# A change to a kernel

A Trainium2 kernel in raw Bass. Each change is traced through the code before it is run; then its result is given, and at the end why.

## The inputs

From the reference program:

~~~python
kernel_name = 'mk_adj_preln_d4_adj_r2_2c6823'
~~~

The reference program's inputs, by name, type and shape:

~~~text
x: float32 [4096, 256]
adj: float32 [4096, 4096]
L0_gnn_weightr: float32 [256, 256]
L0_gnn_weightd: float32 [256, 256]
L0_gnn_bias: float32 [256]
L1_gnn_W: float32 [256, 256]
L1_gnn_b: float32 [256]
L2_gnn_W: float32 [256, 256]
L2_gnn_b: float32 [256]
L3_gnn_W: float32 [256, 256]
L3_gnn_b: float32 [256]
~~~

## The kernel

This version passes the check below.

~~~python
import concourse.bass as bass
from concourse import mybir
from contextlib import ExitStack
P = 128
N = 4096
C = 256
T = N // P
KT = C // P
CHUNK = 512
CT = CHUNK // P
NCH = N // CHUNK
STREAMED = 3
STAGES = 3
BURST = 7
LENGTHS = (8, 10, 12, 14, 14, 14, 20, 21, 28, 28)
H_BOUND = C ** 0.5
G_SCALE = 2.0 ** 15 / H_BOUND
H_SCALE = 2.0 ** 10
LN_EPS = 1e-5
LEAK = 0.01
F32 = mybir.dt.float32
F16 = mybir.dt.float16
F8 = mybir.dt.float8e4
I32 = mybir.dt.int32
ALU = mybir.AluOpType
ACT = mybir.ActivationFunctionType
AX = mybir.AxisListType
def plan_partials():
    halves = [(ch, 0) for ch in range(STREAMED, NCH)] + [(ch, 1) for ch in reversed(range(STREAMED, NCH))]
    units = [(ch, c, n) for (ch, c), n in zip(halves[-len(LENGTHS):], LENGTHS)]
    bursts, u, at = [], 0, 0
    for j in range(T):
        there = 2 * (j // 2) + 2
        steps = []
        while len(steps) < BURST and u < len(units) and at < min(units[u][2], there):
            steps.append((u, at))
            at += 1
        if u < len(units) and at == units[u][2]:
            u, at = u + 1, 0
        bursts.append(steps)
    assert u == len(units)
    return units, bursts
def build(nc, x_in, adj, wr, wd, b0, w1t, b1, w2t, b2, w3, b3, out):
    ctx = ExitStack()
    with ctx:
        def sb(name, shape, dt):
            return ctx.enter_context(nc.sbuf_tensor(name, shape, dt))
        def sem(name):
            return ctx.enter_context(nc.semaphore(name))
        x_dram = nc.dram_tensor("x_between_layers", (N, C), F32, kind="Internal").ap()
        g_dram = nc.dram_tensor("g_next", (NCH, P, CT * 2 * C), F16, kind="Internal").ap()
        units, bursts = plan_partials()
        first_left = {(ch, c): n for ch, c, n in units}
        partial_dram = nc.dram_tensor("partial_sums", (len(units), P, CHUNK), F32, kind="Internal").ap()
        a8 = sb("a8", [P, T, N], F8)
        g = sb("g", [P, T, 2, C], F16)
        arena = sb("arena", [P, 4 * (N // 2)], F32)
        stage = arena[:, 0:STAGES * (N // 2)].rearrange("p (s n) -> p s n", s=STAGES)
        def part(first, words):
            return arena[:, first:first + words]
        CW = CT * C
        pooledT = part(0, 2 * CW).rearrange("p (b k n) -> p b k n", b=2, k=KT)
        pooled_parts = part(0, 2 * CW).bitcast(F16).rearrange("p (b s k n) -> p b s k n", b=2, s=2, k=KT)
        x = part(2 * CW, 2 * CW).rearrange("p (b t c) -> p b t c", b=2, t=CT)
        update = part(4 * CW, CW).rearrange("p (t c) -> p t c", t=CT)
        gfull = part(5 * CW, CW).rearrange("p (t c) -> p t c", t=CT)
        g_out = part(6 * CW, CW).bitcast(F16).rearrange("p (t s c) -> p t s c", t=CT, s=2)
        w_raw = part(4 * CW, 3 * KT * C).rearrange("p (l k n) -> p l k n", l=3, k=KT)
        partial_out = part(6 * CW, CW).rearrange("p (b n) -> p b n", b=2)
        partial_in = part(7 * CW, CW).rearrange("p (k n) -> p k n", k=KT)
        w_in_raw = part(7 * CW, 2 * KT * C).rearrange("p (w k n) -> p w k n", w=2, k=KT)
        diag = part(7 * CW, CW // 2).bitcast(F16).rearrange("p (b t n) -> p b t n", b=2, t=CT)
        odd_diag = part(7 * CW + CW // 2, CT * P).rearrange("p (t n) -> p t n", t=CT)
        slots = sb("slots", [P, 6, KT, C], F32)
        y0 = slots[:, 0]
        x_pairs = slots[:, 1:3]
        w_in = slots[:, 3:5].rearrange("p w k n -> p (w k n)").bitcast(F16) \
            .rearrange("p (w s k n) -> p w s k n", w=2, s=2, k=KT)
        hT = slots[:, 5].rearrange("p a c -> p (a c)").bitcast(F16) \
            .rearrange("p (s k b n) -> p s k b n", s=2, k=KT, b=2)
        w_proj = slots[:, 0:4].rearrange("p l k n -> p (l k n)").bitcast(F16) \
            .rearrange("p (l s k n) -> p l s k n", l=4, s=2, k=KT)
        bias = slots[:, 4:6].rearrange("p s a c -> p (s a) c")
        ident = sb("ident", [P, P], F32)
        rowsum = sb("rowsum", [P, T, 2], F32)
        deg1 = sb("deg1", [P, T], F32)
        deg = sb("deg", [P, T], F32)
        deg_bits = sb("deg_bits", [P, T], I32)
        deg_odd = sb("deg_odd", [P, T], F32)
        deg_even = sb("deg_even", [P, T], F32)
        dinv1 = sb("dinv1", [P, T], F32)
        dinv = sb("dinv", [P, T], F32)
        out_scale = sb("out_scale", [P, 4, T], F32)
        g_scale = sb("g_scale", [P, 4, T], F32)
        wmax_part = sb("wmax_part", [P, 1], F32)
        wmax = sb("wmax", [P, 2], F32)
        maxes_part = sb("maxes_part", [P, 4], F32)
        maxes = sb("maxes", [P, 4], F32)
        w_unit = sb("w_unit", [P, 2, 3], F32)
        pooled_unit = sb("pooled_unit", [P, 2], F32)
        stats = sb("stats", [P, CT, 6], F32)
        mv = sb("mv", [P, CT, 2], F32)
        radicand = sb("radicand", [P, CT], F32)
        root = sb("root", [P, CT], F32)
        y0_scale = sb("y0_scale", [P, 2], F32)
        ln_scale = sb("ln_scale", [P, CT], F32)
        ln_bias = sb("ln_bias", [P, CT], F32)
        newton_a = sb("newton_a", [P, T], F32)
        newton_b = sb("newton_b", [P, T], F32)
        bank = [ctx.enter_context(nc.psum_tensor(f"bank{k}", [P, CHUNK], F32)) for k in range(8)]
        def acc(ch):
            k = 2 * ((ch + 1) % 2)
            return bank[k], bank[k + 1]
        def acc_streamed(ch):
            return bank[2 * ch], bank[2 * ch + 1]
        def y_of(ch, q):
            return bank[4 + 2 * ((ch + 1) % 2) + q // 2][:, (q % 2) * C:(q % 2 + 1) * C]
        partial_bank, input_bank = bank[6], bank[7]
        w_in_loaded = sem("w_in_loaded")
        bias_in = sem("bias_in")
        proj_in = sem("proj_in")
        x_pair_in = [sem("x_pair_in0"), sem("x_pair_in1")]
        stage_in = [sem(f"stage_in{s}") for s in range(STAGES)]
        partial_copied = sem("partial_copied")
        partial_stored = [sem("partial_stored0"), sem("partial_stored1")]
        partial_loaded = sem("partial_loaded")
        partial_added = sem("partial_added")
        partial_summed = sem("partial_summed")
        x_in_sb = [sem("x_in_sb0"), sem("x_in_sb1")]
        x_stored = [sem("x_stored0"), sem("x_stored1")]
        g_spilled = sem("g_spilled")
        g_in = [sem(f"g_in{k}") for k in range(NCH)]
        ident_made = sem("ident_made")
        wmax_part_made = sem("wmax_part_made")
        wmax_made = sem("wmax_made")
        diag_added = sem("diag_added")
        a8_made = sem("a8_made")
        streamed = sem("streamed")
        h_made = sem("h_made")
        hT_done = sem("hT_done")
        hT_copied = sem("hT_copied")
        hT_low = sem("hT_low")
        w_in_made = sem("w_in_made")
        y0_done = sem("y0_done")
        g0_made = sem("g0_made")
        maxes_part_made = sem("maxes_part_made")
        maxes_made = sem("maxes_made")
        pooled_unit_made = sem("pooled_unit_made")
        w_proj_made = sem("w_proj_made")
        acc_done = sem("acc_done")
        group_used = sem("group_used")
        diag_patched = sem("diag_patched")
        pooled_made = sem("pooled_made")
        pooled_hi = sem("pooled_hi")
        pooled_lo = sem("pooled_lo")
        last_y_done = sem("last_y_done")
        last_x_made = sem("last_x_made")
        y_done = sem("y_done")
        y_read = sem("y_read")
        tanh_in = sem("tanh_in")
        tanh_done = sem("tanh_done")
        gfull_made = sem("gfull_made")
        ln_made = sem("ln_made")
        hi_made = sem("hi_made")
        g_made = sem("g_made")
        x_made = sem("x_made")
        odd_made = sem("odd_made")
        odd_diag_made = sem("odd_diag_made")
        diag_made = sem("diag_made")
        waits_past = sem("waits_past")
        dve_step = sem("dve_step")
        pool_step = sem("pool_step")
        block = ctx.enter_context(nc.Block())
        x_in_pairs = x_in.rearrange("(i b p) c -> i p b c", p=P, b=2)
        def chunks_of(a):
            return a.rearrange("(n t p) c -> n p t c", p=P, t=CT)
        def partials_up_to(ch):
            return sum(1 for uch, _, _ in units if uch <= ch)
        copied_behind = {j: [] for j in range(T)}
        for j, steps in enumerate(bursts):
            for u, at in steps:
                if at == units[u][2] - 1:
                    copied_behind[min(j + 3, T - 1)].append(u)
        def buffer_of(ch):
            return ch % 2 if ch < NCH - 1 else 0
        def wait_past(eng, sem_, value):
            eng.wait_ge(sem_, value)
            if not isinstance(value, int):
                eng.sem_inc(waits_past, 1)
        @block.sync
        def _(sp):
            sp.dma_start(x_pairs[:, 0], x_in_pairs[0]).then_inc(x_pair_in[0], 16)
            def load_blocks(m, blocks, first):
                for k in range(2 * blocks):
                    if not (first and k < STAGES):
                        sp.wait_ge(a8_made, m * 6 + (k + 1 - STAGES))
                    sp.dma_start(stage[:, k % STAGES, :],
                                 adj[bass.ds((m * 3 + k // 2) * P, P), (k % 2) * (N // 2):(k % 2 + 1) * (N // 2)]) \
                        .then_inc(stage_in[k % STAGES], 16)
                    if first and k == 0:
                        for i, w in enumerate((wr, wd)):
                            sp.dma_start(w_in_raw[:, i], w.rearrange("(k p) n -> p k n", p=P)).then_inc(w_in_loaded, 16)
                    if first and k == 1:
                        sp.dma_start(x_pairs[:, 1], x_in_pairs[1]).then_inc(x_pair_in[1], 16)
            load_blocks(0, 3, True)
            with nc.sync.Fori(1, T // 3) as m:
                load_blocks(m, 3, False)
            load_blocks(T // 3, T % 3, False)
            sp.wait_ge(a8_made, 2 * T)
            for k, w in enumerate((w1t, w2t, w3)):
                sp.dma_start(w_raw[:, k], w.rearrange("(k p) n -> p k n", p=P)).then_inc(proj_in, 16)
            for b in range(2):
                sp.dma_start(x[:, b], chunks_of(x_in)[b]).then_inc(x_in_sb[b], 16)
            sp.wait_ge(y0_done, T // 2)
            for l, b in enumerate((b0, b1, b2, b3)):
                sp.dma_start(bias[:, l, :], b.rearrange("(a c) -> a c", a=1).to_broadcast([P, C])) \
                    .then_inc(bias_in, 16)
            def after_chunk(layer, ch, b, src, src_ch):
                n = ch + layer * NCH
                sp.wait_ge(x_made, n + 1)
                sp.dma_start(chunks_of(x_dram if layer < 3 else out)[ch], x[:, b]).then_inc(x_stored[b], 16)
                if layer < 3:
                    sp.wait_ge(g_made, n + 1)
                    g_flat = g_out.rearrange("p t s c -> p (t s c)")
                    if isinstance(ch, int) and ch == NCH - 1:
                        sp.wait_ge(acc_done, (layer + 1) * NCH - STREAMED)
                        sp.dma_start(g[:, ch * CT:].rearrange("p t s c -> p (t s c)"), g_flat).then_inc(g_in[ch], 16)
                    else:
                        sp.dma_start(g_dram[ch], g_flat).then_inc(g_spilled, 16)
                if src is not None:
                    sp.wait_ge(x_stored[b], (ch - b) * 8 + (16 + layer * (NCH // 2) * 16))
                    sp.dma_start(x[:, b], chunks_of(src)[src_ch]).then_inc(x_in_sb[b], 16)
            for ch in range(NCH):
                after_chunk(0, ch, ch % 2, x_in if ch < NCH - 2 else x_dram, (ch + 2) % NCH)
            for layer in range(1, 4):
                src = x_dram
                with nc.sync.Fori(0, NCH // 2 - 1) as pair:
                    for b in range(2):
                        after_chunk(layer, pair * 2 + b, b, src, pair * 2 + (b + 2))
                for b in range(2 if layer < 3 else 1):
                    after_chunk(layer, NCH - 2 + b, b, x_dram if layer < 3 else None, b)
            for q in range(CT):
                sp.wait_ge(last_x_made, q + 1)
                sp.dma_start(chunks_of(out)[NCH - 1, :, q, :], x[:, 1, q, :]).then_inc(x_stored[1], 16)
            sp.wait_ge(x_stored[0], 16 * 4 * (NCH // 2))
            sp.wait_ge(x_stored[1], 16 * (4 * (NCH // 2) + CT - 1))
        @block.gpsimd
        def _(pool):
            pool.memset(ident[:, :], 0.0).then_inc(pool_step, 1)
            pool.wait_ge(pool_step, 1)
            pool.affine_select(out=ident[:, :], in_=ident[:, :], compare_op=ALU.not_equal, fill=1.0,
                               base=0, pattern=[[-1, P]], channel_multiplier=1).then_inc(ident_made, 1)
            pool.wait_ge(wmax_part_made, 1)
            pool.partition_all_reduce(wmax[:, 0:1], wmax_part[:, 0:1], P,
                                      bass.bass_isa.ReduceOp.max).then_inc(wmax_made, 1)
            pool.wait_ge(ident_made, 1)
            for j in range(T):
                pool.wait_ge(a8_made, 2 * j + 2)
                at = a8[:, j, j * P:(j + 1) * P]
                pool.tensor_tensor(at, at, ident[:, :], ALU.add, saturate=False).then_inc(diag_added, 1)
                if j == T - 1:
                    pool.wait_ge(maxes_part_made, 2)
                    pool.partition_all_reduce(maxes[:, :], maxes_part[:, :], P, bass.bass_isa.ReduceOp.max) \
                        .then_inc(maxes_made, 1)
                for u in copied_behind[j]:
                    pool.wait_ge(partial_copied, u + 1)
                    pool.dma_start(partial_dram[u], partial_out[:, u % 2, :]).then_inc(partial_stored[u % 2], 16)
            def load_partials(ch):
                for u, (uch, c, _) in enumerate(units):
                    if uch == ch:
                        pool.wait_ge(partial_stored[u % 2], 16 * (u // 2 + 1))
                        pool.dma_start(partial_in[:, c, :], partial_dram[u]).then_inc(partial_loaded, 16)
            def add_partials(ch):
                pool.wait_ge(partial_loaded, 16 * partials_up_to(ch))
                pool.wait_ge(pooled_made, 2 * (ch + 1))
                for c in range(KT):
                    if (ch, c) in first_left:
                        at = pooledT[:, buffer_of(ch), c, :]
                        pool.tensor_tensor(at, at, partial_in[:, c, :], ALU.add).then_inc(partial_added, 1)
                if ch + 1 < NCH:
                    pool.wait_ge(partial_added, partials_up_to(ch))
                    load_partials(ch + 1)
            def patch_diagonal(layer, ch):
                if layer == 0 and ch < STREAMED:
                    pool.wait_ge(streamed, T)
                else:
                    pool.wait_ge(acc_done, layer * NCH + ch + 1 - STREAMED)
                if layer == 2:
                    pool.tensor_tensor(odd_diag[:, :, :], ident.rearrange("p (a n) -> p a n", a=1).to_broadcast([P, CT, P]),
                                       deg_odd[:, ch * CT:(ch + 1) * CT].rearrange("p (t a) -> p t a", a=1)
                                       .to_broadcast([P, CT, P]), ALU.mult).then_inc(odd_diag_made, 1)
                    pool.wait_ge(odd_diag_made, ch + 1)
                for q in range(CT):
                    at = a8[:, ch * CT + q, (ch * CT + q) * P:(ch * CT + q + 1) * P]
                    last = pool.tensor_tensor(at, at, odd_diag[:, q, :] if layer == 2 else ident[:, :],
                                              ALU.subtract if layer == 0 else ALU.add, saturate=False)
                    if layer == 2 and q == CT - 1:
                        last.then_inc(diag_patched, 1)
                        pool.wait_ge(diag_patched, 2 * NCH + ch + 1)
                        return
                last.then_inc(diag_patched, 1)
            def bring_back(layer, k):
                group = g[:, k * CT:(k + 1) * CT].rearrange("p t s c -> p (t s c)")
                pool.wait_ge(group_used, layer * (NCH - 1) + k + 1)
                pool.wait_ge(g_spilled, 16 * (layer * (NCH - 1) + k + 1))
                pool.dma_start(group, g_dram[k]).then_inc(g_in[k], 16)
            load_partials(STREAMED)
            pool.wait_ge(odd_made, 1)
            for layer in range(3):
                for ch in range(NCH - 1):
                    if layer == 0 and ch >= STREAMED:
                        add_partials(ch)
                    patch_diagonal(layer, ch)
                for k in range(NCH - 1):
                    if layer == 0 and k == NCH - 3:
                        add_partials(NCH - 1)
                    bring_back(layer, k)
                patch_diagonal(layer, NCH - 1)
        @block.tensor
        def _(pe):
            def transpose_h(i):
                pe.wait_ge(h_made, i + 1)
                for k in range(KT):
                    for b in range(2):
                        last = nc.tensor.transpose(input_bank[:, (k * 2 + b) * P:(k * 2 + b + 1) * P],
                                                   x_pairs[:, i % 2, b, k * P:(k + 1) * P], ident[:, :])
                last.then_inc(hT_done, 1)
            def input_product(i):
                pe.wait_ge(hT_low, i + 1)
                for b in range(2):
                    for k in range(KT):
                        for h, w in ((0, 0), (0, 1), (1, 0)):
                            last = nc.tensor.matmul(input_bank[:, b * C:(b + 1) * C], hT[:, h, k, b, :],
                                                    w_in[:, i // (T // 4), w, k, :],
                                                    start=(k == 0 and h + w == 0), stop=(k == KT - 1 and h == 1))
                last.then_inc(y0_done, 1)
            def pool_half(bank_, ch, c, j, first, last):
                for s in range(2):
                    done = nc.tensor.matmul(bank_[:, :], g[:, j, s, c * P:(c + 1) * P],
                                            a8[:, j, ch * CHUNK:(ch + 1) * CHUNK],
                                            start=(first and s == 0), stop=(last and s == 1))
                return done
            def pool_block(banks, ch, j, last_block=True):
                for c in range(KT):
                    done = pool_half(banks[c], ch, c, j, j == 0, last_block and j == T - 1)
                return done
            def partial_burst(steps):
                for u, j in steps:
                    ch, c, n = units[u]
                    if j == 0 and u > 0:
                        pe.wait_ge(partial_copied, u)
                    done = pool_half(partial_bank, ch, c, j, j == 0, j == n - 1)
                    if j == n - 1:
                        done.then_inc(partial_summed, 1)
            pe.wait_ge(ident_made, 1)
            transpose_h(0)
            pe.wait_ge(w_in_made, 1)
            input_product(0)
            for i in range(T // 2):
                pe.wait_ge(g0_made, i + 1)
                if i + 1 < T // 2:
                    transpose_h(i + 1)
                for b in range(2):
                    j = 2 * i + b
                    pe.wait_ge(diag_added, j + 1)
                    for ch in range(STREAMED):
                        last = pool_block(acc_streamed(ch), ch, j)
                    last.then_inc(streamed, 1)
                    partial_burst(bursts[j])
                    if b == 0 and i + 1 < T // 2:
                        input_product(i + 1)
            def early(ch):
                return min(first_left.get((ch, c), 0) for c in range(KT)) + 10
            def pool_chunk(layer, ch, n, before, diagonal):
                if layer is not None:
                    wait_past(pe, diag_patched, (layer - 1) * NCH + (ch + 1))
                last_of_layer = ch == NCH - 1
                done, groups = None, 0
                for j in range(T):
                    if layer is not None and j % CT == 0:
                        wait_past(pe, g_in[j // CT], layer * 16)
                    if layer is None:
                        for c in range(KT):
                            first = first_left.get((ch, c), 0)
                            if j >= first:
                                done = pool_half(acc(ch)[c], ch, c, j, j == first, j == T - 1)
                    else:
                        done = pool_block(acc(ch), ch, j, last_block=not diagonal)
                    passed = (j + 1) // CT
                    if last_of_layer and done is not None and groups < passed < NCH and not diagonal:
                        done.then_inc(group_used, passed - groups)
                        groups = passed
                    for at, step in before:
                        if j == at:
                            step()
                if diagonal:
                    for q in range(CT):
                        for c in range(KT):
                            for s in range(2):
                                done = nc.tensor.matmul(
                                    acc(ch)[c][:, q * P:(q + 1) * P],
                                    g[:, ch * CT + q, s, c * P:(c + 1) * P], diag[:, ch % 2, q, :],
                                    start=False, stop=(q == CT - 1 and s == 1))
                done.then_inc(acc_done, 1)
            def project_tile(y, q, k, parity, weights):
                for p, w in ((0, 0), (0, 1), (1, 0)):
                    done = nc.tensor.matmul(y, pooled_parts[:, parity, p, k, q * P:(q + 1) * P], weights[:, w, k, :],
                                            start=(k == 0 and p + w == 0), stop=(k == KT - 1 and p == 1))
                return done
            def project(ch, n, weights):
                pe.wait_ge(pooled_lo, n * 2 - (2 * NCH - 4))
                pe.wait_ge(y_read, n - 1)
                for q in range(CT):
                    for k in range(KT):
                        done = project_tile(y_of(ch, q), q, k, ch % 2, weights)
                done.then_inc(y_done, 1)
            def untranspose(ch):
                pe.wait_ge(pooled_made, ch * 2 + 2)
                if ch >= STREAMED:
                    pe.wait_ge(partial_added, partials_up_to(ch))
                if ch == 0:
                    pe.wait_ge(partial_copied, len(units))
                if ch == 1:
                    pe.wait_ge(pooled_made, 2 * STREAMED)
                if ch >= 2:
                    pe.wait_ge(y_read, ch - 1)
                for q in range(CT):
                    for k in range(KT):
                        done = nc.tensor.transpose(y_of(ch, q)[:, k * P:(k + 1) * P],
                                                   pooledT[:, buffer_of(ch), k, q * P:(q + 1) * P], ident[:, :])
                done.then_inc(y_done, 1)
            for ch in range(STREAMED, NCH):
                if ch == STREAMED:
                    pe.wait_ge(pooled_made, 2)
                    before = [(2, lambda: untranspose(0)), (8, lambda: untranspose(1)),
                              (16, lambda: untranspose(2))]
                    pool_chunk(None, ch, None, before, False)
                else:
                    pool_chunk(None, ch, ch, [(early(ch), lambda: untranspose(ch - 1))], False)
            def pool_layer(layer, diagonal):
                for ch in range(NCH):
                    n = layer * NCH + ch
                    w = w_proj[:, layer - 1] if ch == 0 else w_proj[:, layer]
                    before = [(3 if ch > 0 else 6, lambda: project(ch - 1, n - 1, w))]
                    if diagonal:
                        before.append((T - 1, lambda: pe.wait_ge(diag_made, ch + 1)))
                    pool_chunk(layer, ch, n, before, diagonal)
            pe.wait_ge(w_proj_made, 1)
            with nc.tensor.Fori(1, 3) as layer:
                pool_layer(layer, False)
            pool_layer(3, True)
            pe.wait_ge(y_read, 4 * NCH - 1)
            pe.wait_ge(pooled_lo, 2 * 3 * NCH + 1)
            for q in range(CT):
                project_tile(bank[4 + q][:, 0:C], q, 0, (NCH - 1) % 2, w_proj[:, 3])
            pe.wait_ge(pooled_lo, 2 * 3 * NCH + 2)
            for q in range(CT):
                done = project_tile(bank[4 + q][:, 0:C], q, 1, (NCH - 1) % 2, w_proj[:, 3])
                done.then_inc(last_y_done, 1)
        @block.scalar
        def _(act):
            def convert(j):
                for h in range(2):
                    k = 2 * j + h
                    act.wait_ge(stage_in[k % STAGES], 16 * (k // STAGES + 1))
                    nc.scalar.activation(a8[:, j, h * (N // 2):(h + 1) * (N // 2)], stage[:, k % STAGES, :],
                                         ACT.Copy, accum_out=rowsum[:, j, h:h + 1], saturate=False) \
                        .then_inc(a8_made, 1)
            def copy_hT(i):
                act.wait_ge(hT_done, i + 1)
                if i > 0:
                    act.wait_ge(y0_done, i)
                nc.scalar.activation(hT[:, 0].rearrange("p k b n -> p (k b n)"), input_bank[:, :], ACT.Relu) \
                    .then_inc(hT_copied, 1)
                if i + 2 < T // 2:
                    act.dma_start(x_pairs[:, i % 2], x_in_pairs[i + 2]).then_inc(x_pair_in[i % 2], 16)
            for j in range(T):
                convert(j)
                if j == 0:
                    copy_hT(0)
                for u in copied_behind[j]:
                    act.wait_ge(partial_summed, u + 1)
                    if u >= 2:
                        act.wait_ge(partial_stored[u % 2], 16 * (u // 2))
                    nc.scalar.copy(partial_out[:, u % 2, :], partial_bank[:, :]).then_inc(partial_copied, 1)
                if j % 2 == 0 and j > 0:
                    copy_hT(j // 2)
            act.wait_ge(streamed, T)
            for ch in range(STREAMED):
                if ch == 2:
                    act.wait_ge(y_done, 1)
                for c in range(KT):
                    nc.scalar.copy(pooledT[:, ch % 2, c, :], acc_streamed(ch)[c][:, :]).then_inc(pooled_made, 1)
            def copy_pooled(ch):
                act.wait_ge(acc_done, ch - (STREAMED - 1))
                act.wait_ge(y_done, ch if ch == NCH - 1 else ch - 1)
                for c in range(KT):
                    nc.scalar.copy(pooledT[:, buffer_of(ch), c, :], acc(ch)[c][:, :]).then_inc(pooled_made, 1)
            def pooled_high(parity, n, src=None):
                act.wait_ge(y_done, n - 1)
                for c in range(KT):
                    nc.scalar.activation(pooled_parts[:, parity, 0, c, :], src[c] if src else acc(parity)[c][:, :],
                                         ACT.Copy, scale=pooled_unit[:, 1:2]).then_inc(pooled_hi, 1)
            def g_hi(layer, n):
                if layer == 3:
                    return
                if layer == 2:
                    act.wait_ge(tanh_in, n - (2 * NCH - 1))
                    nc.scalar.activation(update[:, :, :], update[:, :, :], ACT.Tanh).then_inc(tanh_done, 1)
                if layer == 0 and n < NCH - 1:
                    act.wait_ge(ln_made, n + 1)
                    for q in range(CT):
                        last = nc.scalar.activation(gfull[:, q, :], x[:, n % 2, q, :], ACT.Relu,
                                                    bias=ln_bias[:, q:q + 1], scale=ln_scale[:, q:q + 1])
                    last.then_inc(gfull_made, 1)
                act.wait_ge(gfull_made, n + 1)
                if layer > 0 or not isinstance(n, int) or n > 0:
                    act.wait_ge(g_spilled, n * 16 - layer * 16)
                nc.scalar.activation(g_out[:, :, 0, :], gfull[:, :, :], ACT.Relu).then_inc(hi_made, 1)
            for b in range(2):
                act.wait_ge(partial_stored[b], 16 * ((len(units) + 1 - b) // 2))
            copied_after = {0: 3, 1: 4, 2: 5, 4: 6, 5: 7}
            for ch in range(NCH):
                if ch == NCH - 2:
                    act.wait_ge(pooled_unit_made, 1)
                    act.wait_ge(partial_added, len(units))
                    pooled_high((NCH - 1) % 2, NCH - 1, [pooledT[:, buffer_of(NCH - 1), c, :] for c in range(KT)])
                g_hi(0, ch)
                if ch in copied_after:
                    copy_pooled(copied_after[ch])
            for layer in range(1, 4):
                if layer < 3:
                    act.wait_ge(g_in[NCH - 1], 16 * layer)
                with nc.scalar.Fori(0, NCH // 2) as pair:
                    for b in range(2):
                        n = pair * 2 + (layer * NCH + b)
                        act.wait_ge(acc_done, n - (STREAMED - 1))
                        pooled_high(b, n)
                        g_hi(layer, n)
        @block.vector
        def _(dve):
            class Steps:
                def __init__(self):
                    self.base, self.taken = 0, 0
                def after(self, ins, before_norm=False):
                    ins.then_inc(dve_step, 1)
                    self.taken += 1
                    if before_norm:
                        wait_past(dve, dve_step, self.base + self.taken)
                    else:
                        dve.wait_ge(dve_step, self.base + self.taken)
                def loop(self, start, stop, body, per_pass):
                    total = self.base + self.taken
                    with nc.vector.Fori(start, stop) as i:
                        self.base = (i - start) * per_pass + total
                        self.taken = 0
                        body(i)
                        assert self.taken == per_pass, (self.taken, per_pass)
                    self.base = 0
                    self.taken = total + per_pass * (stop - start)
            st = Steps()
            after = st.after
            V = nc.vector
            def rsqrt(dst, src, a, b):
                after(V.tensor_scalar(a.bitcast(I32), src.bitcast(I32), 1, None, ALU.logical_shift_right))
                after(V.tensor_scalar(dst.bitcast(I32), a.bitcast(I32), -1.0, float(0x5f3759df),
                                      ALU.mult, ALU.add))
                for _ in range(3):
                    after(V.tensor_tensor(a, dst, dst, ALU.mult))
                    after(V.scalar_tensor_tensor(b, a, -0.5, src, ALU.mult, ALU.mult))
                    after(V.scalar_tensor_tensor(dst, b, 1.5, dst, ALU.add, ALU.mult))
            RSQRT_STEPS = 11
            def norm_stats(tiles, n, var_out, factor=1.0):
                for q in range(n):
                    last = V.bn_stats(stats[:, q, :], tiles[:, q, :])
                after(last, before_norm=True)
                for q in range(n):
                    last = V.bn_aggr(mv[:, q, :], stats[:, q, :])
                after(last)
                after(V.tensor_scalar(var_out, mv[:, 0:n, 1], LN_EPS, factor, ALU.add, ALU.mult))
            def pair_step(i, parity, norm, weigh):
                if norm:
                    tiles = x_pairs[:, parity]
                    wait_past(dve, x_pair_in[parity], (i - parity) * 8 + 16)
                    norm_stats(tiles, 2, radicand[:, 2:4], H_SCALE ** -2)
                if weigh:
                    dve.wait_ge(hT_copied, i)
                    V.scalar_tensor_tensor(hT[:, 1].rearrange("p k b n -> p (k b n)"), input_bank[:, :], 0.0,
                                           hT[:, 0].rearrange("p k b n -> p (k b n)"), ALU.max, ALU.subtract) \
                        .then_inc(hT_low, 1)
                if weigh:
                    cols = bass.ds((i - 1) * 2, 2)
                    dve.wait_ge(a8_made, i * 4)
                    after(V.scalar_tensor_tensor(radicand[:, 0:2], rowsum[:, cols, 0], 1.0, rowsum[:, cols, 1],
                                                 ALU.add, ALU.add))
                    V.tensor_copy(deg1[:, cols], radicand[:, 0:2])
                used = slice(0 if weigh else 2, 4 if norm else 2)
                rsqrt(root[:, used], radicand[:, used], newton_a[:, used], newton_b[:, used])
                if norm:
                    for b in range(2):
                        last = V.tensor_scalar(tiles[:, b, :], tiles[:, b, :], mv[:, b, 0:1],
                                               root[:, 2 + b:3 + b], ALU.subtract, ALU.mult)
                    last.then_inc(h_made, 1)
                if weigh:
                    V.tensor_copy(dinv1[:, cols], root[:, 0:2])
                    after(V.tensor_scalar(y0_scale[:, :], root[:, 0:2], 2.0 / C / H_SCALE, None, ALU.mult))
                    dve.wait_ge(y0_done, i)
                    for b in range(2):
                        last = V.tensor_scalar(y0[:, b, :], input_bank[:, b * C:(b + 1) * C],
                                               y0_scale[:, b:b + 1], None, ALU.mult)
                    after(last)
                    pair = g[:, cols]
                    after(V.tensor_copy(pair[:, :, 0, :], y0[:, :, :]))
                    V.tensor_tensor(pair[:, :, 1, :], y0[:, :, :], pair[:, :, 0, :], ALU.subtract) \
                        .then_inc(g0_made, 1)
                    dve.wait_ge(g0_made, i)
            pair_step(0, 0, True, False)
            dve.wait_ge(w_in_loaded, 16 * 2)
            V.tensor_reduce(wmax_part[:, 0:1], w_in_raw.rearrange("p w k n -> p (w k n)"), AX.X, ALU.max,
                            apply_absolute_value=True).then_inc(wmax_part_made, 1)
            dve.wait_ge(wmax_made, 1)
            after(V.tensor_scalar(wmax[:, 0:1], wmax[:, 0:1], C * 2.0 ** -15, 1e-30, ALU.mult, ALU.max))
            after(V.reciprocal(wmax[:, 1:2], wmax[:, 0:1]))
            after(V.tensor_scalar(wmax[:, 1:2], wmax[:, 1:2], C / 2, None, ALU.mult))
            after(V.tensor_scalar(w_in[:, :, 0], w_in_raw[:, :], wmax[:, 1:2], None, ALU.mult))
            V.scalar_tensor_tensor(w_in[:, :, 1], w_in_raw[:, :], wmax[:, 1:2], w_in[:, :, 0],
                                   ALU.mult, ALU.subtract).then_inc(w_in_made, 1)
            dve.wait_ge(h_made, 1)
            pair_step(1, 1, True, True)
            st.loop(1, T // 4, lambda m: [pair_step(m * 2 + b, b, True, True) for b in range(2)],
                    2 * (3 + 1 + RSQRT_STEPS + 3))
            pair_step(T // 2, 0, False, True)
            after(V.tensor_scalar(deg[:, :], deg1[:, :], -1.0, 1.0, ALU.add, ALU.max))
            V.tensor_reduce(maxes_part[:, 3:4], deg[:, :], AX.X, ALU.max).then_inc(maxes_part_made, 1)
            dve.wait_ge(proj_in, 16 * 3)
            V.tensor_reduce(maxes_part[:, 0:3], w_raw.rearrange("p l k n -> p l (k n)"), AX.X, ALU.max,
                            apply_absolute_value=True).then_inc(maxes_part_made, 1)
            V.tensor_scalar(out_scale[:, 0, :], dinv1[:, :], wmax[:, 0:1], None, ALU.mult)
            rsqrt(dinv[:, :], deg[:, :], newton_a[:, :], newton_b[:, :])
            V.tensor_scalar(out_scale[:, 1, :], dinv[:, :], 1.0 / G_SCALE, None, ALU.mult)
            V.tensor_scalar(out_scale[:, 2, :], dinv1[:, :], 1.0 / G_SCALE, None, ALU.mult)
            after(V.reciprocal(newton_a[:, :], deg[:, :]))
            V.tensor_scalar(out_scale[:, 3, :], newton_a[:, :], 1.0 / G_SCALE, None, ALU.mult)
            V.tensor_scalar(g_scale[:, 1, :], dinv[:, :], G_SCALE, None, ALU.mult)
            V.tensor_scalar(g_scale[:, 2, :], dinv1[:, :], G_SCALE, None, ALU.mult)
            V.memset(g_scale[:, 3, :], G_SCALE)
            after(V.tensor_copy(deg_bits[:, :], deg[:, :]))
            after(V.tensor_scalar(deg_bits[:, :], deg_bits[:, :], 1, None, ALU.bitwise_and))
            V.tensor_copy(deg_odd[:, :], deg_bits[:, :]).then_inc(odd_made, 1)
            dve.wait_ge(odd_made, 1)
            after(V.tensor_tensor(deg_even[:, :], deg[:, :], deg_odd[:, :], ALU.subtract))
            after(V.memset(w_proj[:, 0], 0.0))
            for k in range(KT):
                V.tensor_copy(w_proj[:, 0, 0, k, k * P:(k + 1) * P], ident[:, :])
            dve.wait_ge(maxes_made, 1)
            V.tensor_scalar(w_unit[:, 0, :], maxes[:, 0:3], 2.0 ** -14, 1e-30, ALU.mult, ALU.max)
            after(V.tensor_scalar(pooled_unit[:, 0:1], maxes[:, 3:4], 1.0, 2.0, ALU.add, ALU.mult))
            V.reciprocal(pooled_unit[:, 1:2], pooled_unit[:, 0:1]).then_inc(pooled_unit_made, 1)
            after(V.reciprocal(w_unit[:, 1, :], w_unit[:, 0, :]))
            for l in range(3):
                V.tensor_scalar(out_scale[:, l + 1, :], out_scale[:, l + 1, :], w_unit[:, 0, l:l + 1],
                                pooled_unit[:, 0:1], ALU.mult, ALU.mult)
                last = V.tensor_scalar(w_proj[:, l + 1, 0], w_raw[:, l], w_unit[:, 1, l:l + 1], None, ALU.mult)
            V.tensor_scalar(out_scale[:, 0, T - CT:], out_scale[:, 0, T - CT:], pooled_unit[:, 0:1], None, ALU.mult)
            after(last)
            for l in range(3):
                last = V.scalar_tensor_tensor(w_proj[:, l + 1, 1], w_raw[:, l], w_unit[:, 1, l:l + 1],
                                              w_proj[:, l + 1, 0], ALU.mult, ALU.subtract)
            last.then_inc(w_proj_made, 1)
            dve.wait_ge(w_proj_made, 1)
            dve.wait_ge(bias_in, 16 * 4)
            def make_diag(ch, parity):
                for q in range(CT):
                    last = V.tensor_scalar(diag[:, parity, q, :], ident[:, :],
                                           deg_even[:, bass.ds(ch * CT + q, 1)], None, ALU.mult)
                last.then_inc(diag_made, 1)
            def scale_y(layer, ch, parity):
                n = ch + layer * NCH
                dve.wait_ge(y_done, n + 1)
                for q in range(CT):
                    last = V.scalar_tensor_tensor(update[:, q, :], y_of(parity, q),
                                                  out_scale[:, layer, bass.ds(ch * CT + q, 1)],
                                                  bias[:, layer, :], ALU.mult, ALU.add)
                last.then_inc(y_read, 1)
                dve.wait_ge(y_read, n + 1)
                if layer == 0:
                    after(V.scalar_tensor_tensor(update[:, :, :], update[:, :, :], LEAK, update[:, :, :],
                                                 ALU.mult, ALU.max))
            def new_x(layer, ch, parity):
                n = ch + layer * NCH
                xs = x[:, parity]
                if layer == 2:
                    V.tensor_copy(stats[:, 0, 0:1], update[:, CT - 1, 0:1]).then_inc(tanh_in, 1)
                    dve.wait_ge(tanh_done, ch + 1)
                dve.wait_ge(x_in_sb[parity], (n - parity) * 8 + 16)
                if layer == 3:
                    V.scalar_tensor_tensor(xs, update[:, :, :], 0.0, xs, ALU.max, ALU.add).then_inc(x_made, 1)
                    dve.wait_ge(x_made, n + 1)
                    return
                V.tensor_tensor(xs, update[:, :, :], xs, ALU.add).then_inc(x_made, 1)
                wait_past(dve, x_made, n + 1)
                norm_stats(xs, CT, radicand[:, 0:CT])
                rsqrt(root[:, 0:CT], radicand[:, 0:CT], newton_a[:, 0:CT], newton_b[:, 0:CT])
                after(V.tensor_tensor(ln_scale[:, :], root[:, 0:CT], g_scale[:, layer + 1, bass.ds(ch * CT, CT)],
                                      ALU.mult))
                if layer == 0 and ch < NCH - 1:
                    V.scalar_tensor_tensor(ln_bias[:, :], mv[:, :, 0], -1.0, ln_scale[:, :],
                                           ALU.mult, ALU.mult).then_inc(ln_made, 1)
                    return
                for q in range(CT):
                    last = V.tensor_scalar(gfull[:, q, :], xs[:, q, :], mv[:, q, 0:1],
                                           ln_scale[:, q:q + 1], ALU.subtract, ALU.mult)
                last.then_inc(gfull_made, 1)
            def g_lo(layer, ch):
                n = ch + layer * NCH
                dve.wait_ge(gfull_made, n + 1)
                dve.wait_ge(hi_made, n + 1)
                V.scalar_tensor_tensor(g_out[:, :, 1, :], gfull[:, :, :], 0.0, g_out[:, :, 0, :],
                                       ALU.max, ALU.subtract).then_inc(g_made, 1)
                dve.wait_ge(g_made, n + 1)
            def pooled_low(ch, parity, n, src=None):
                for c in range(KT):
                    dve.wait_ge(pooled_hi, n * 2 - (2 * NCH - 3 - c))
                    V.scalar_tensor_tensor(pooled_parts[:, parity, 1, c, :], src[c] if src else acc(ch)[c][:, :],
                                           pooled_unit[:, 1:2], pooled_parts[:, parity, 0, c, :],
                                           ALU.mult, ALU.subtract).then_inc(pooled_lo, 1)
            def finish(layer, ch, parity):
                pooled_low(parity, parity, ch + layer * NCH)
                scale_y(layer, ch, parity)
                new_x(layer, ch, parity)
                if layer < 3:
                    g_lo(layer, ch)
            scale_y(0, 0, 0)
            for ch in range(NCH):
                new_x(0, ch, ch % 2)
                if ch + 2 < NCH:
                    scale_y(0, ch + 1, (ch + 1) % 2)
                if ch + 2 == NCH:
                    pooled_low(ch + 1, (ch + 1) % 2, ch + 1, [pooledT[:, buffer_of(ch + 1), c, :] for c in range(KT)])
                g_lo(0, ch)
                if ch + 2 == NCH:
                    scale_y(0, ch + 1, (ch + 1) % 2)
            norm_steps = 3 + RSQRT_STEPS + 1
            finish_steps = [None, norm_steps, norm_steps, 0]
            for layer in range(1, 4):
                def pair_of_chunks(pair):
                    for b in range(2):
                        ch = pair * 2 + b
                        if layer == 3:
                            dve.wait_ge(acc_done, ch + (3 * NCH + 1 - STREAMED))
                        finish(layer, ch, b)
                        if layer == 3:
                            make_diag_ahead(ch, b)
                def make_diag_ahead(ch, b):
                    make_diag(ch + 2, b)
                if layer < 3:
                    st.loop(0, NCH // 2, pair_of_chunks, 2 * finish_steps[layer])
                else:
                    for b in range(2):
                        make_diag(b, b)
                    st.loop(0, NCH // 2 - 1, pair_of_chunks, 0)
                    finish(3, NCH - 2, 0)
            pooled_low(NCH - 1, (NCH - 1) % 2, 4 * NCH - 1)
            dve.wait_ge(x_in_sb[1], 16 * 4 * (NCH // 2))
            for q in range(CT):
                dve.wait_ge(last_y_done, q + 1)
                after(V.scalar_tensor_tensor(update[:, q, :], bank[4 + q][:, 0:C],
                                             out_scale[:, 3, T - CT + q:T - CT + q + 1], bias[:, 3, :],
                                             ALU.mult, ALU.add))
                V.scalar_tensor_tensor(x[:, 1, q, :], update[:, q, :], 0.0, x[:, 1, q, :], ALU.max, ALU.add) \
                    .then_inc(last_x_made, 1)
_INS = ["x", "adj", "L0_gnn_weightr", "L0_gnn_weightd", "L0_gnn_bias", "L1_gnn_W", "L1_gnn_b",
        "L2_gnn_W", "L2_gnn_b", "L3_gnn_W", "L3_gnn_b"]
def kernel(**inputs):
    import numpy as _np
    import concourse.bacc as _bacc
    from concourse import mybir as _mybir
    from concourse.bass_utils import run_bass_kernel_spmd as _run
    nc = _bacc.Bacc("TRN2", target_bir_lowering=False, num_devices=1)
    arrays, args = {}, []
    for name in _INS:
        a = _np.asarray(inputs[name])
        if name in ("L1_gnn_W", "L2_gnn_W"):
            a = a.T
        a = _np.ascontiguousarray(a)
        arrays[f"in_{name}"] = a
        args.append(nc.dram_tensor(f"in_{name}", a.shape, _mybir.dt.from_np(a.dtype), kind="ExternalInput").ap())
    out = nc.dram_tensor("out", (4096, 256), _mybir.dt.float32, kind="ExternalOutput").ap()
    build(nc, *args, out)
    r = _run(nc, [arrays], core_ids=[0])
    return r.results[0]["out"]
~~~

## The check

Each version is built for the chip and then run in the instruction-level simulator with its race detector on. The run must end, and the outputs must be finite and agree with the reference within bounds. A version can fail by a data race, a semaphore race, a deadlock, NaN or inf, wrong values, a read of memory that it has not written, or a refusal by the build. The simulator fills memory that was never written with NaN and refuses most reads of bytes that still belong to an earlier tile.

## Change 1, to the kernel above

~~~diff
--- before.py
+++ after.py
@@ -12,7 +12,7 @@
 STREAMED = 3
 STAGES = 3
 BURST = 7
-LENGTHS = (8, 10, 12, 14, 14, 14, 20, 21, 28, 28)
+LENGTHS = (6, 8, 10, 12, 14, 14, 20, 24, 28, 28)
 H_BOUND = C ** 0.5
 G_SCALE = 2.0 ** 15 / H_BOUND
 H_SCALE = 2.0 ** 10
@@ -344,9 +344,11 @@
                 for c in range(KT):
                     done = pool_half(banks[c], ch, c, j, j == 0, last_block and j == T - 1)
                 return done
-            def partial_burst(steps):
+            def partial_burst(behind, steps):
                 for u, j in steps:
                     ch, c, n = units[u]
+                    if j == behind + 1:
+                        pe.wait_ge(diag_added, j + 1)
                     if j == 0 and u > 0:
                         pe.wait_ge(partial_copied, u)
                     done = pool_half(partial_bank, ch, c, j, j == 0, j == n - 1)
@@ -366,7 +368,7 @@
                     for ch in range(STREAMED):
                         last = pool_block(acc_streamed(ch), ch, j)
                     last.then_inc(streamed, 1)
-                    partial_burst(bursts[j])
+                    partial_burst(j, bursts[j])
                     if b == 0 and i + 1 < T // 2:
                         input_product(i + 1)
             def early(ch):
~~~

### Trace

1. Hunk 1 changes LENGTHS to (6, 8, 10, 12, 14, 14, 20, 24, 28, 28). This feeds `units`, `bursts`, `first_left`, `copied_behind` and `early`. Hunk 2 gives `partial_burst` a `behind` argument and adds `pe.wait_ge(diag_added, j + 1)` when a step's block is `behind + 1`. Hunk 3 passes `j` as `behind`. No buffer or semaphore is new.

2. Units by `halves`: u0=(3,0) 6, u1=(4,0) 8, u2=(5,0) 10, u3=(6,0) 12, u4=(7,0) 14, u5=(7,1) 14, u6=(6,1) 20, u7=(5,1) 24, u8=(4,1) 28, u9=(3,1) 28.

3. Does `assert u == len(units)` hold? With `there = 2*(j//2)+2`: j=0 takes blocks 0,1; j=2 takes 2,3; j=4 takes 4,5 and ends u0. u1: j=5 takes 0..5, j=6 takes 6,7, end. u2 ends at 8, u3 at 10, u4 at 12, u5 at 14. u6: 15 (7), 16 (14), 17 (18), 18 (20, end). u7: 19 (7), 20 (14), 21 (21), 22 (24, end). u8: 23, 24, 25, 26, end. u9: 27, 28, 29, 30, end. All ten finish, so the assert holds.

4. Which steps read a diagonal block still being changed? Pool writes a8 block j only in chunk j//4. u7 (chunk 5) now reads blocks 20..23. Burst 22 takes 21, 22, 23 under a loop wait of `diag_added >= 23`, covering blocks 0..22. Block 23 is `behind + 1`, so the new wait asks for 24, which includes Pool's add on block 23. u8 reaches 16..19 in burst 25, and u9 reaches 12..15 in burst 28, both behind. Odd bursts never exceed their own j. Every such read is ordered.

5. Are g and the converted a8 of block behind+1 ready? `g0_made >= i+1` follows both tiles of the pair in g, and `pair_step` waits `a8_made, i * 4` before that. Both halves of both blocks are converted.

6. Can the new wait hang? In burst 22, Pool must reach j=23: `a8_made >= 48` is already met by step 5. Earlier Pool items are copies at 7, 9, 11, 13, 15, 17, 21 (finish burst + 3), each for a unit PE finished by burst 18. ACT has passed them, since it has converted block 23. In burst 0, block 1 needs `diag_added` 2 and `a8_made` 4, also implied by `g0_made` 1. Pool's `maxes_part_made` wait comes after its add at j=31. No cycle there.

7. Can the start of a unit hang? u1 starts in burst 5 and waits `partial_copied` 1, which ACT gives after convert(7). Before it, ACT runs copy_hT(3), needing `hT_done` 4 and `y0_done` 3. PE issued transpose_h(3) at i=2 before burst 4, and input_product(2) at i=1. DVE's `h_made` 4 needs `a8_made` 12, given by convert(5). Middle: u7 starts in burst 19, copy after convert(21), copy_hT(10) needs transpose_h(10), issued at i=9 before burst 18. Last: u9 in burst 27, copy after convert(29), copy_hT(14) needs transpose_h(14), issued at i=13. All close.

8. Double buffering of `partial_out`: copy u waits `partial_stored[u % 2] >= 16*(u//2)`; Pool issued store u-2 at a smaller index. Each parity has one store in flight, so separate DMA counts do not mix, the hazard the Trainium skill's DMA page describes. Bank 6 is rewritten only after `partial_copied, u`.

9. Later chunks: `first_left` is (3: 6,28), (4: 8,28), (5: 10,24), (6: 12,20), (7: 14,14). Each half starts at its first remaining block with `start`, so blocks 0..31 are summed once. Each half has its own bank (0..3), so no `start` clears another sum.

10. `early` becomes 18, 20, 22, 24 for chunks 4..7. untranspose(3) at block 18 needs `pooled_made` 8 and `partial_added` 2. ACT's copy needs only `acc_done` 1 and `y_done` 2; Pool's add follows patch_diagonal(0,2) and `streamed`. untranspose(6) at block 24 of chunk 7 needs add_partials(6), behind `acc_done` 3. Banks 0,1 for chunk 5 are free because untranspose(3) already waited in chunk 4. Chunk 7 still begins at 14, so `group_used` gets 3, then ones, as before.

11. untranspose(0) writes bank 6 after `partial_copied, len(units)`; the last copy follows convert(31), needing burst 30 and no later one.

12. Nothing open was found. The riskiest access is u7's read of a8 block 23, chunk 5, in burst 22, closed by `pe.wait_ge(diag_added, j + 1)`. The forecast is a pass.

Verdict before the run: it passes the check (chance of passing: 92 in 100).

### Result

The version passed the check.

## Why change 1 passed

A near version failed with a data race:

~~~text
RaceCondition: Single-core race (core 0)
READ(a8) without proper synchronization with prior op WRITE(a8) which is Pool instruction #41, but this READ is only synchronized with Pool instructions through #40.
Prior Instruction I-474 :  PL TensorTensor wait:S[a8_made]>=48 out=[dt.float8e4@a8_set+97152:[[131072, 128], [1, 128]]] in=[dt.float8e4@a8_set+97152:[[131072, 128], [1, 128]], dt.float32@ident_set:[[128, 128], [1, 128]]] op=AluOpType.add  update:S[diag_added]++1
[cut]
~~~

From that version to this one:

~~~diff
--- before.py
+++ after.py
@@ -345,7 +345,9 @@
                     done = pool_half(banks[c], ch, c, j, j == 0, last_block and j == T - 1)
                 return done
-            def partial_burst(steps):
+            def partial_burst(behind, steps):
                 for u, j in steps:
                     ch, c, n = units[u]
+                    if j == behind + 1:
+                        pe.wait_ge(diag_added, j + 1)
                     if j == 0 and u > 0:
                         pe.wait_ge(partial_copied, u)
@@ -367,5 +369,5 @@
                         last = pool_block(acc_streamed(ch), ch, j)
                     last.then_inc(streamed, 1)
-                    partial_burst(bursts[j])
+                    partial_burst(j, bursts[j])
                     if b == 0 and i + 1 < T // 2:
                         input_product(i + 1)
~~~

`bursts` lets an even burst take one block beyond its own: `there = 2 * (j // 2) + 2`. With the new lengths u7, chunk 5, has 24 blocks, and burst 22 takes 21, 22 and 23. Chunk 5 contains the diagonal tile of block 23, which Pool rewrites with `pool.tensor_tensor(at, at, ident[:, :], ALU.add, saturate=False).then_inc(diag_added, 1)`. The loop's `pe.wait_ge(diag_added, j + 1)` asks only for 23 there. The new wait under `if j == behind + 1:` asks for 24, so PE reads after the add. Pool can supply it, since `g0_made` 12 already implies `a8_made` 48.

The near version lacks that wait and the `behind` argument. Its message names a Pool add waiting `S[a8_made]>=48`, which is 2·23+2, at offset 97152 = 23·4096 + 23·128: block 23's diagonal. The reader was synchronized one Pool instruction short. The message prints no reader; likely it is the `pool_half` matmul of burst 22. The deciding rule comes from code and message: a read of `a8` needs a wait that covers the last write of those bytes. The passing kernel before the change stopped u7 at 21 blocks, so block 23 was read for chunk 5 only in the later pass.

On a chip. No chip run of this version is shown, and a pass in the simulator leaves that open.

The trace in hindsight. The forecast was right. Step 4 decided it: it found block 23 in burst 22 and the wait for 24. Step 6 rightly closed the hang that this wait might have caused.

Step 4 is false in "u9 reaches 12..15 in burst 28": burst 28 takes blocks 7 to 13 and burst 29 takes 14 to 20, so 14 and 15 fall in burst 29. Both are still behind, so the order holds.

Step 10 is false in "ACT's copy needs only `acc_done` 1 and `y_done` 2": `g_hi(0, ch)` stands before `copy_pooled(3)` on that queue and waits `ln_made` 1, fed from `y_done` 1. No cycle results.

The pass settles the hang doubts of steps 6, 7 and 10 for the simulator.

To carry over. When a schedule table is lengthened so that a burst may read one block ahead, list each block whose bytes another engine still patches and check that the wait before that read counts that block's patch, and that the patching engine can reach it without anything that the waiting one issues after the wait.
